# A change to a kernel

A Trainium2 kernel in raw Bass. Each change is traced through the code before it is run; then its result is given, and at the end why.

## The inputs

From the reference program:

~~~python
kernel_name = 'mk_recurrent_d2_jaxref_r8_2ba5a2'
~~~

The reference program's inputs, by name, type and shape:

~~~text
L0_attn_x: float32 [2, 1024, 128]
L0_attn_Wq: float32 [128, 128]
L0_attn_bq: float32 [128]
L0_attn_Wk: float32 [128, 128]
L0_attn_bk: float32 [128]
L0_attn_Wv: float32 [128, 128]
L0_attn_bv: float32 [128]
L0_attn_Wp: float32 [128, 128]
L0_attn_bp: float32 [128]
L0_attn_bias_table: float32 [249, 16]
L0_attn_temperature: float32 [1]
L0_ffn_router_w: float32 [8, 128]
L0_ffn_expert_bias: float32 [8]
L0_ffn_w1: float32 [8, 256, 128]
L0_ffn_w3: float32 [8, 256, 128]
L0_ffn_w2: float32 [8, 128, 256]
L0_ffn_sw1: float32 [2, 256, 128]
L0_ffn_sw3: float32 [2, 256, 128]
L0_ffn_sw2: float32 [2, 128, 256]
L1_attn_W_Q: float32 [128, 128]
L1_attn_W_K: float32 [128, 128]
L1_attn_W_V: float32 [128, 128]
L1_attn_W_O: float32 [128, 128]
L1_ffn_ln1_w: float32 [128]
L1_ffn_ln1_b: float32 [128]
L1_ffn_ln2_w: float32 [128]
L1_ffn_ln2_b: float32 [128]
L1_ffn_smha_sim: float32 [128, 8]
L1_ffn_smha_gates: float32 [8]
L1_ffn_q_proj: float32 [8, 128, 128]
L1_ffn_k_proj: float32 [8, 128, 128]
L1_ffn_v_proj: float32 [8, 128, 128]
L1_ffn_o_proj: float32 [8, 128, 128]
L1_ffn_moe_sim: float32 [128, 8]
L1_ffn_moe_gates: float32 [8]
L1_ffn_w1: float32 [8, 128, 128]
L1_ffn_w2: float32 [8, 128, 128]
~~~

## The kernel

This version passes the check below. Parts that the changes do not touch are left out, as marked.

~~~python
import math
from contextlib import ExitStack
import concourse.bass as bass
from concourse import mybir
F32 = mybir.dt.float32
BF16 = mybir.dt.bfloat16
F32R = mybir.dt.float32r
ALU = mybir.AluOpType
ACT = mybir.ActivationFunctionType
AX = mybir.AxisListType
P = 128
C = 128
BATCH, SEQ = 2, 1024
TOK = BATCH * SEQ
NT = TOK // P
NC = TOK // 512
HEADS, HD = 16, 8
HG = 4
NG = HEADS // HG
GROUPS = BATCH * NG
KT = SEQ // P
PARTS = 3
PAIRS = HG // 2
HALVES = 2 * GROUPS
ROWS = 6 * HD
# ... lines 26 to 28 left out
RINGS, LEAD_RING = (3, 4), 2
# ... lines 30 to 34 left out
LEAD_FROM, LEAD_REST = 10, 8
# ... lines 36 to 68 left out
def lead_parts(first):
    parts, n = [[] for _ in range(LEAD_FROM)] + [[]], 0
    for what in first:
        if what[0] in ("S", "M") and n == 2:
            parts.append([])
            n = 0
        n += what[0] == "S"
        parts[-1].append(what)
    return parts
# ... lines 78 to 80 left out
TAIL = [(HALVES - 2, i) for i in range(4)] + [(HALVES - 1, i) for i in range(8)]
AHEAD = 16
def stands_before(layer, H, stream, ends):
    if layer == 0:
        upto = min(LEAD_SCORES + SCORES_A_HALF * H, KT * HG * 2 * HALVES // 2)
        return [n for n, what in enumerate(stream) if what[0] == "S"][upto - 1] + 1
    return [n for n, what in enumerate(stream) if what[0] == "S"][ends[0] + 14 - 1] + 1
def s_stream(layer):
    stream, late, ends = [], [], []
    for H in range(HALVES):
        for n, what in enumerate(s_units(layer, H)):
# ... lines 92 to 96 left out
        if layer == 1 and H == 0:
            stream += [("K", H), ("M", H)]
            continue
        late += [("K", H, COMBINE_AFTER), ("M", H, MAX_AFTER[layer])]
# ... lines 101 to 103 left out
def second_of_pair(what):
    return what[0] == "S" and what[2] % 2 == 1
def two_halves(layer, H):
    return layer == 0 or H % 2 == 1
def cost(what):
    return what[5] + 60 if what[0] == "S" else 200
def even_steps(stream, first):
    at, plan = first, []
    for H in range(HALVES):
        here = []
        for i in range(len(t_steps(1, H))):
            count = HG if H else (8, 8, 8, 10)[i]
            n, step = 0, []
            while at < len(stream) and (n < count or stream[at][0] != "S"):
# ... lines 118 to 127 left out
def partners(step):
    count = sum(what[0] == "S" for what in step)
    wider = (count - HG) // 2
    slots, n = [[] for _ in range(HG)], 0
    room = [1 + 2 * (wider // HG + (j < wider % HG)) if count else 0 for j in range(HG)]
    j = 0
    for what in step:
# ... lines 135 to 138 left out
def s_plan(layer):
    stream, ends = s_stream(layer)
    if layer == 1:
        first = stands_before(1, 0, stream, ends)
        return stream[:first], even_steps(stream, first)
    marks = [min(stands_before(layer, H, stream, ends), len(stream)) if H + 1 < HALVES else len(stream) for H in range(HALVES)]
    plan = []
    for H in range(HALVES):
        part = stream[marks[H]:marks[H + 1] if H + 1 < HALVES else len(stream)]
        steps = t_steps(layer, H)
        t_total, total = sum(512 - off for _, off in steps), sum(cost(x) for x in part)
        here, done, i, t_done = [[] for _ in steps], 0, 0, 512 - steps[0][1]
        for what in part:
            while i < len(steps) - 1 and done * t_total >= total * t_done and not (layer == 0 and second_of_pair(what)):
                i += 1
                t_done += 512 - steps[i][1]
            here[i].append(what)
            done += cost(what)
        plan.append(here)
    return stream[:marks[0]], plan
def ring_of(layer):
    first, plan = s_plan(layer)
    place, n = {}, 0
    for what in first + [w for H in plan for step in H for w in step]:
# ... lines 163 to 166 left out
def ring_banks(layer, first, count):
    lead = sum(what[0] != "K" for what in first) if layer == 0 else 0
    banks = [U % (LEAD_RING if U < lead else RINGS[layer]) for U in range(count)]
    before = [max((V for V in range(U) if banks[V] == banks[U]), default=None) for U in range(count)]
    return banks, before
# ... lines 172 to 179 left out
CHAIN_0 = {"hs": 14, "stats": 15, "sqrt": 15, "norm": 16, "z": 17, "split": 19, "rows": 18, "logits": 19, "gate": 20, "comb": 21}
CHAIN_1 = {"hs": 22, "stats": 23, "sqrt": 23, "norm": 23, "z": 26, "split": 29, "rows": 28, "logits": 30, "gate": 31, "comb": 33}
# ... lines 182 to 198 left out
def block_net(nc, a, out):
    ctx = ExitStack()
    with ctx:
# ... lines 202 to 207 left out
        q_dram = [dram(f"q_dram{l}", (GROUPS * HG, ROWS, SEQ), BF16) for l in range(2)]
        k_dram = [dram(f"k_dram{l}", (GROUPS * HG, TROWS, SEQ), BF16) for l in range(2)]
        sum_dram = [dram(f"sum_dram{l}", (HALVES, HG, 512), F32) for l in range(2)]
        drev_dram = dram("drev_dram", (NG, HG, 2, PARTS, DREV), BF16)
        comb_dram = [dram(f"comb_dram{n}", (P, P), F32) for n in range(3)]
        PS = ctx.enter_context(nc.psum_tensor("PS", [P, 8 * 512], F32))
        def bank(n, lo=0, hi=512):
            return PS[:, n * 512 + lo:n * 512 + hi]
        xT = sb("xT", [P, TOK])
        xnT = sb("xnT", [P, TOK])
# ... lines 218 to 229 left out
        wq = sb("wq", [P, 2, C])
        wk = sb("wk", [P, 2, C])
# ... lines 232 to 283 left out
        ztok = at(40, 8).rearrange("p (t c) -> p t c", t=NT)
# ... lines 285 to 289 left out
        q32b, k32b = [at(16, 4), at(24, 4)], [at(20, 4), at(28, 4)]
        sum_rows = combT
        qspb = [bf(k, 6).rearrange("p (a t) -> p a t", a=PARTS) for k in (100, 112)]
        kspb = [bf(k, 6).rearrange("p (a t) -> p a t", a=PARTS) for k in (106, 118)]
        late_pairs = ((q32b[1], qspb[1]), (k32b[1], kspb[1]))
        first_stats = at(24, 1)[:, 0:6 * KT].rearrange("p (t n) -> p t n", t=KT)
# ... lines 296 to 353 left out
        z_ready = sem("z_ready")
        ss_ready, norm_ready = sem("ss_ready"), sem("norm_ready")
        tr_ps, tr_ev = sem("tr_ps"), sem("tr_ev")
        q_ps, k_ps, v_ps = sem("q_ps"), sem("k_ps"), sem("v_ps")
        q_ev, k_ev, v_ev = sem("q_ev"), sem("k_ev"), sem("v_ev")
        hi_done, rest_done, mid_done, split_done = sem("hi_done"), sem("rest_done"), sem("mid_done"), sem("split_done")
# ... lines 360 to 373 left out
        att = [{n: sem(f"{n}{l}") for n in (
            "ld0", "ld1", "ld2", "ld3", "m_ld",
            "ring_full", "ring_free", "st_ps", "e_done", "av_done", "o_ev", "mx_ready", "mp_ready", "v_staged",
            "sum_in", "sum_inv", "sum_out", "rb_in", "r_done", "pj_ps", "pj_ev")}
            for l in range(2)]
# ... lines 379 to 391 left out
        for l in range(2):
# ... lines 393 to 398 left out
            banks, before = ring_banks(l, first_part, count)
# ... lines 400 to 415 left out
        def steps_before(l, H):
            return sum(len(t_steps(l, K)) for K in range(H))
# ... lines 418 to 423 left out
        def turn_bank(what, lo=0, hi=512):
# ... lines 425 to 455 left out
        def store_qk(eng, l, b):
            if l == 1 and b == 1:
                eng.wait_ge(rest_done, 9)
            else:
                eng.wait_ge(split_done, 4 * l + 2 * b + 1)
# ... lines 461 to 466 left out
            if l == 1 and b == 1:
                eng.wait_ge(rest_done, 10)
            else:
                eng.wait_ge(split_done, 4 * l + 2 * b + 2)
# ... lines 471 to 478 left out
        def _(sp):
# ... lines 480 to 482 left out
            first = [(dst[:, 0, :], a[name]) for dst, name in ((wq, "L0_attn_Wq"), (wk, "L0_attn_Wk"), (wv, "L0_attn_Wv"))]
# ... lines 484 to 517 left out
            def max_rows(l, H):
# ... lines 519 to 522 left out
                for j in range(HG):
                    row, first = 64 * (j % 2) + ROWS, 12 * (PAIRS * (j % 2) + j // 2)
                    dst = Qs[l][G][row:row + PARTS, j // 2, 512 * h:512 * (h + 1)].rearrange("p (q t) -> p q t", t=P)
                    sp.dma_start(dst, mrow[first:first + 12, H % 2, :]).then_inc(A["m_ld"], 16)
# ... lines 527 to 616 left out
            sp.wait_ge(split_done, 4)
# ... lines 618 to 639 left out
            def rw_behind(H, *experts):
                sp.wait_ge(att[1]["st_ps"], HG * steps_before(1, H + 1))
# ... lines 642 to 645 left out
            sp.wait_ge(att[1]["st_ps"], HG * steps_before(1, HALVES))
# ... lines 647 to 650 left out
            sp.wait_ge(att[1]["r_done"], HALVES)
# ... lines 652 to 668 left out
        def _(pool):
# ... lines 670 to 699 left out
            def attention(l):
                A = att[l]
                pool.wait_ge(v_ev, 4 if l == 0 else 6)
                def stage(G):
                    if G >= 2:
                        pool.wait_ge(A["av_done"], steps_before(l, 2 * (G - 1)))
                    src = V[:, G, :, :].rearrange("p k (j c) -> p k j c", j=HG)
                    g.tensor_copy(Vst[:, G % 2, :, :, 0:HD], src).then_inc(A["v_staged"], 1)
                def max_parts(H):
# ... lines 709 to 721 left out
                    g.tensor_tensor(part[2], rest, part[1], ALU.subtract).then_inc(A["mp_ready"], 1)
                def normalise(H):
                    G, h = H // 2, H % 2
                    pool.wait_ge(A["rb_in"], 16 * (H + 1))
                    g.tensor_tensor(OT[:, G, 512 * h:512 * (h + 1)], Osb[:, h, :], RB[l][:, h, :], ALU.mult).then_inc(A["r_done"], 1)
# ... lines 727 to 747 left out
                for n, (src, dst) in enumerate(late_pairs):
                    pool.wait_ge(hi_done, 4 + 2 + n + 1)
                    g.tensor_tensor(src, src, dst[:, 0, :], ALU.subtract).then_inc(rest_done, 1)
                max_parts(0)
                for n, (src, dst) in enumerate(late_pairs):
                    pool.wait_ge(mid_done, 4 + 2 + n + 1)
                    g.tensor_tensor(dst[:, 2, :], src, dst[:, 1, :], ALU.subtract).then_inc(rest_done, 1)
# ... lines 755 to 767 left out
            def weights_split(n, half):
# ... lines 769 to 774 left out
                for k in (0, 256):
                    own.link(g.tensor_copy(hi[:, k:k + 256], w[:, k:k + 256]))
                    g.tensor_tensor(lo[:, k:k + 256], w[:, k:k + 256], hi[:, k:k + 256], ALU.subtract).then_inc(ew_split, 1)
# ... lines 778 to 781 left out
            own.link(g.memset(Vst[:, :, :, :, HD:HD + 1], 1.0))
            def weights_lo(q):
                pool.wait_ge(whi_made, q + 1)
                g.tensor_tensor(w_r[:, q % 2, 1, :], w13[:, q % 2, :], w_r[:, q % 2, 0, :], ALU.subtract).then_inc(wlo_made, 1)
            def gate_unit(k):
# ... lines 787 to 789 left out
                if routed(k):
# ... lines 791 to 793 left out
                    g.tensor_tensor(fu[:, k % 4, :], fu[:, k % 4, :], cwb[:, (e - 1) % 2, chunk(part_of(k))], ALU.mult).then_inc(g_made, 1)
            weights_lo(0)
            for c in range(NC):
                part = slice(512 * c, 512 * (c + 1))
                pool.wait_ge(xhi_made, c + 1)
                g.tensor_tensor(x_r[1][:, part], xnT[:, part], x_r[0][:, part], ALU.subtract).then_inc(xlo_made, 1)
            def rest_of_sums():
                pool.wait_ge(comb_stored, 16)
                own.link(g.memset(combT[:, :], 0.0))
                g.affine_select(out=combT[:, :], in_=combT[:, :], compare_op=ALU.not_equal, fill=1.0, base=-HD,
                                pattern=[[-32, HG], [0, 32]], channel_multiplier=1).then_inc(const_done, 1)
            attention(0)
            attention(1)
            pool.wait_ge(mw_hi, 1)
            w = fw[:, 4 * 1024:5 * 1024].rearrange("p (e c) -> p e c", e=EXP)
            g.tensor_tensor(w_e_lo[4], w, w_e_hi[4], ALU.subtract).then_inc(mw_split, 1)
            for c in range(NC):
                pool.wait_ge(n2hi_made, c + 1)
                g.tensor_tensor(n2_r[1][:, chunk(c)], xnT[:, chunk(c)], n2_r[0][:, chunk(c)], ALU.subtract).then_inc(n2lo_made, 1)
        @block.scalar
        def _(act):
            s = nc.scalar
            def copies(first, dst, count_from):
                for c in range(NC):
                    act.wait_ge(tr_ps, count_from + c + 1)
                    s.activation(dst(c), bank(first + c), ACT.Copy).then_inc(tr_ev, 1)
            def split_hi(l, b):
                part = slice(b * SEQ, (b + 1) * SEQ)
                pairs = ((q32b[b], qspb[b]), (k32b[b], kspb[b])) if l else (
                    (q32[:, part], qsp[:, :, part]), (k32[:, part], ksp[:, :, part]))
                for n, (src, dst) in enumerate(pairs):
                    act.wait_ge(q_ev if n == 0 else k_ev, 4 * l + 2 * b + 2)
                    s.activation(dst[:, 0, :], src, ACT.Copy).then_inc(hi_done, 1)
                for n, (src, dst) in enumerate(pairs):
                    act.wait_ge(rest_done, 4 * l + 2 * b + n + 1)
                    s.activation(dst[:, 1, :], src, ACT.Copy).then_inc(mid_done, 1)
            def rows_out(n, b_rows):
                act.wait_ge(rows_ps, n + 1)
                s.activation(lrow[n], bank(b_rows), ACT.Copy).then_inc(rows_ev, 1)
# ... lines 833 to 836 left out
            def attention(l, loads):
                A = att[l]
                def evac(H):
                    act.wait_ge(A["av_done"], steps_before(l, H + 1))
                    if H >= 2:
                        act.wait_ge(A["r_done"], H - 1)
                    s.activation(Osb[:, H % 2, :], bank(7), ACT.Copy).then_inc(A["o_ev"], 1)
                m = 0
                if -1 in loads:
                    loads[-1]()
                if l == 0:
                    for k in range(2, UNITS):
                        gate_half(k)
                    act.wait_ge(y_done, UNITS)
                    for c in range(NC):
                        s.activation(n1T[:, chunk(c)], bank(4 + c), ACT.Silu).then_inc(y_ev, 1)
                for H in range(HALVES):
                    if H in loads:
# ... lines 855 to 861 stand in the diff
                        for j in range(HG):
                            act.wait_ge(A["st_ps"], m + 1)
                            w = 512 - off
                            s.activation(Pr[:, m % 8, 0:w], st_bank(l, m, 0, w), ACT.Exp).then_inc(A["e_done"], 1)
                            m += 1
                        if H >= 1 and i == 0:
                            evac(H - 1)
                        if l == 1 and H == GATE_HALF + 2 and i == 1:
                            gate_exps(2)
                        if l == 1 and (H, i) in TAIL[:EXP]:
                            upper_part(TAIL.index((H, i)))
                evac(HALVES - 1)
            def upper_part(x):
                act.wait_ge(x_made, x + 1)
                wait_unit_used(act, x)
                s.activation(unit_x(x)[0], Xe[x % 2], ACT.Copy).then_inc(ehi_made, 1)
# ... lines 878 to 887 left out
            def weights_hi(q):
# ... lines 889 to 891 left out
                s.activation(w_r[:, q % 2, 0, :], w13[:, q % 2, :], ACT.Copy).then_inc(whi_made, 1)
# ... lines 893 to 902 left out
            copies(0, lambda c: xnT[:, 512 * c:512 * (c + 1)], 4)
            act.wait_ge(w_in, 16 * FIRST_LOADS)
            for b in range(BATCH):
                for c in (2 * b, 2 * b + 1):
                    act.wait_ge(k_ps, c + 1)
                    s.activation(k32[:, 512 * c:512 * (c + 1)], bank(c), ACT.Identity, bias=bk).then_inc(k_ev, 1)
# ... lines 909 to 911 left out
            for c in range(NC):
                part = slice(512 * c, 512 * (c + 1))
                s.activation(x_r[0][:, part], xnT[:, part], ACT.Copy).then_inc(xhi_made, 1)
# ... lines 915 to 927 left out
            attention(0, {
                2: second_batch, 3: lambda: next_group(0, 4, (2, 3)),
                4: lambda: next_group(0, 5, (0, 1)), 5: lambda: next_group(0, 5, (2, 3)),
                6: lambda: next_group(0, 6, (0, 1)), 7: lambda: next_group(0, 6, (2, 3)),
                8: lambda: next_group(0, 7, (0, 1)), 9: lambda: next_group(0, 7, (2, 3))})
            for b in range(BATCH):
# ... lines 934 to 942 stand in the diff
                s.activation(n1T[:, 512 * c:512 * (c + 1)], bank(4 + c), ACT.Identity, bias=ln_b[0], scale=ln_w[0]).then_inc(tr_ev, 1)
            act.wait_ge(tr_ev, 20)
            s.activation(zz.rearrange("p t c -> p (t c)"), n1T[:, :], ACT.Square).then_inc(sq_ready, 1)
            rows_out(1, 4)
            root_squares(1)
            def first_batch():
                act.wait_ge(qk_stored[1][0], 16 * 12)
                next_group(1, 2)
            def later_batch():
                act.wait_ge(z_ready, 12)
# ... lines 953 to 956 left out
            def last_rows():
                act.wait_ge(comb_stored, 32)
                act.wait_ge(att[1]["st_ps"], HG * steps_before(1, HALVES - 2))
# ... lines 960 to 965 left out
            attention(1, {
                -1: first_batch, 1: lambda: next_group(1, 3), 2: later_batch,
# ... lines 968 to 970 left out
                HALVES - 2: last_rows})
            def projected(c):
                act.wait_ge(att[1]["pj_ps"], c + 1)
                if c == 0:
                    act.wait_ge(att[1]["v_staged"], GROUPS)
                s.activation(sT1[:, 512 * c:512 * (c + 1)], bank((3, 7)[c % 2]), ACT.Copy).then_inc(att[1]["pj_ev"], 1)
            def second_qv(n):
                b, c, first = n // 2, n % 2, 4 * (n % 2)
                act.wait_ge(x_used, EXP * (n + 1))
                s.activation(qT[b][:, chunk(c)], bank(first), ACT.Copy, scale=1.0 / math.sqrt(C)).then_inc(x_ev, 1)
                s.activation(vT[b][:, chunk(c)], bank(first + 2), ACT.Copy).then_inc(x_ev, 1)
            for x in range(EXP, NC * EXP):
                upper_part(x)
                if x in (EXP, EXP + 1):
                    projected(x - EXP)
                if x == EXP + 1:
                    second_qv(0)
                if x == 2 * EXP + 1:
                    projected(2)
                    projected(3)
# ... lines 991 to 993 left out
            def chain(b, plan, n):
                if n == plan["hs"]:
                    for c in (2 * b, 2 * b + 1):
                        wait_turn(act, ("hs", c))
                        dst = xtok2[b][:, 4 * (c % 2):4 * (c % 2) + 4, :].rearrange("p t c -> p (t c)")
                        s.activation(dst, turn_bank(("hs", c)), ACT.Copy).then_inc(read_sem(("hs", c)), 1)
                    if b == 0:
                        act.wait_ge(fw_in, 16 * 6)
                        w = fw[:, 4 * 1024:5 * 1024].rearrange("p (e c) -> p e c", e=EXP)
                        s.activation(w_e_hi[4], w, ACT.Copy).then_inc(mw_hi, 1)
                if n == plan["sqrt"]:
# ... lines 1005 to 1007 left out
                if n == plan["z"]:
                    for c in (2 * b, 2 * b + 1):
                        wait_turn(act, ("z", c))
                        s.activation(xnT[:, chunk(c)], turn_bank(("z", c)), ACT.Identity, bias=ln_b[1], scale=ln_w[1])\
# ... lines 1012 to 1014 left out
                    s.activation(zz2[b], xnT[:, b * SEQ:(b + 1) * SEQ], ACT.Square).then_inc(sq_ready, 1)
                if n == plan["split"]:
                    act.wait_ge(o1_ps, 4)
                    for c in (2 * b, 2 * b + 1):
                        s.activation(n2_r[0][:, chunk(c)], xnT[:, chunk(c)], ACT.Copy).then_inc(n2hi_made, 1)
                if n == plan["rows"]:
                    wait_turn(act, ("rows", b))
                    s.activation(lrow2[b], turn_bank(("rows", b)), ACT.Copy).then_inc(read_sem(("rows", b)), 1)
# ... lines 1023 to 1027 left out
            for i in range(STEPS):
                if (i - VALUES_AT - 1) % 4 == 0 and 0 <= (i - VALUES_AT - 1) // 4 < NC:
                    n = (i - VALUES_AT - 1) // 4
                    act.wait_ge(o1_ps, n + 1)
                    s.activation(attnT[:, chunk(n)], bank(6), ACT.Copy).then_inc(o1_ev, 1)
# ... lines 1033 to 1040 left out
                if 2 <= i < TILES + 2:
# ... lines 1042 to 1045 left out
                    for part in range(1 + half):
# ... lines 1047 to 1049 left out
                        s.activation(PT[half][:, k0:k1, (qt % 4) * P:(qt % 4 + 1) * P],
                                     turn_bank(what, 0, (k1 - k0) * P).rearrange("p (k q) -> p k q", q=P), ACT.Copy).then_inc(read_sem(what), 1)
                chain(0, CHAIN_0, i)
                chain(1, CHAIN_1, i)
            for b in range(BATCH):
                for u in range(2 * EXP):
                    U = 16 * b + u
# ... lines 1057 to 1067 left out
            for c in range(NC):
                act.wait_ge(fin_ps, c + 1)
                s.activation(otok[:, 4 * c:4 * c + 4, :].rearrange("p t c -> p (t c)"), bank(c), ACT.Copy).then_inc(fin_ev, 1)
        @block.vector
        def _(dve):
# ... lines 1073 to 1075 left out
            def layer_norm(n, src, dst, ready=None):
# ... lines 1077 to 1090 left out
                for t in range(NT):
                    ins = v.tensor_scalar(dst[:, t, :], src[:, t, :], mean[:, t:t + 1], rs[:, t:t + 1], ALU.subtract, ALU.mult)
                    if t % 4 == 3:
                        ins.then_inc(z_ready, 1)
# ... lines 1095 to 1107 left out
            def scaled(b, n, src, dst):
# ... lines 1109 to 1111 left out
                for t in range(KT * b, KT * (b + 1)):
                    ins = v.tensor_scalar(dst[:, t, :], src[:, t, :], small[:, 0, t:t + 1], small[:, 2, t:t + 1], ALU.subtract, ALU.mult)
                    if t % 4 == 3:
                        ins.then_inc(z_ready, 1)
            def batch_norm(b, st):
                for c in (2 * b, 2 * b + 1):
                    dve.wait_ge(tr_ps, 8 + 4 * b + c % 2 + 1)
                    v.tensor_copy(xtok[:, 4 * c:4 * c + 4, :].rearrange("p t c -> p (t c)"), bank(row_bank(c))).then_inc(tr_ev, 1)
                dve.wait_ge(tr_ev, 8 + 4 * b + 2)
                moments(b, st, xtok)
                scaled(b, 2 + 2 * b, xtok, ztok)
                dve.wait_ge(z_ready, 4 * b + 6)
                moments(b, st, ztok)
            def normal_again(b):
                scaled(b, 3 + 2 * b, ztok, zz)
            def split_rest(l, b):
                part = slice(b * SEQ, (b + 1) * SEQ)
                pairs = ((q32b[b], qspb[b]), (k32b[b], kspb[b])) if l else (
                    (q32[:, part], qsp[:, :, part]), (k32[:, part], ksp[:, :, part]))
                for n, (src, dst) in enumerate(pairs):
                    dve.wait_ge(hi_done, 4 * l + 2 * b + n + 1)
                    v.tensor_tensor(src, src, dst[:, 0, :], ALU.subtract).then_inc(rest_done, 1)
                for n, (src, dst) in enumerate(pairs):
                    dve.wait_ge(mid_done, 4 * l + 2 * b + n + 1)
                    v.tensor_tensor(dst[:, 2, :], src, dst[:, 1, :], ALU.subtract).then_inc(split_done, 1)
# ... lines 1137 to 1160 left out
            def gate_shift(n):
# ... lines 1162 to 1172 left out
                v.tensor_tensor(gated[:, :, :], src[:, :, :], per_token(small[:, 7, tokens(n)], n), ALU.subtract).then_inc(gx_ready, 1)
            def gate_weights(n):
# ... lines 1175 to 1181 left out
                v.tensor_tensor(comb[:, :, :].rearrange("p e t -> p t e"), gated[:, :, :], per_token(small[:, 9, tokens(n)], n),
                                ALU.mult).then_inc(comb_ready, 1)
# ... lines 1184 to 1199 left out
            def gate_logits(n):
# ... lines 1201 to 1205 left out
                own.link(v.tensor_tensor(lg[:, :, :], raw, per_token(gl[:, n, 128:144], n), ALU.mult))
                own.link(v.tensor_tensor(lg[:, :, :], lg[:, :, :], per_expert(gl[:, n, 144:152], n), ALU.mult))
                own.link(v.tensor_tensor(lg[:, :, :], lg[:, :, :], per_expert(erow[:, n, :], n), ALU.subtract))
# ... lines 1209 to 1216 left out
            def second_logits(b):
# ... lines 1218 to 1223 left out
                own.link(v.tensor_tensor(lg[:, :, :], raw, per_token(part[:, 64:72], n), ALU.mult))
                own.link(v.tensor_tensor(lg[:, :, :], lg[:, :, :], per_expert(part[:, 72:80], n), ALU.mult))
                own.link(v.tensor_tensor(lg[:, :, :], lg[:, :, :], per_expert(erow[:, 2, :], n), ALU.subtract))
# ... lines 1227 to 1230 left out
            def second_stats(b):
# ... lines 1232 to 1240 left out
                own.link(v.tensor_scalar(m_, d_, 0.5, None, ALU.mult))
                own.link(v.tensor_tensor(d_, st[:, :, 1], st[:, :, 4], ALU.subtract))
                own.link(v.scalar_tensor_tensor(d_, d_, 0.25, d_, ALU.mult, ALU.mult))
                own.link(v.tensor_tensor(v_, st[:, :, 2], st[:, :, 5], ALU.add))
                own.link(v.scalar_tensor_tensor(v_, v_, 1.0 / C, d_, ALU.mult, ALU.add))
                v.tensor_scalar(v_, v_, LN_EPS, None, ALU.add).then_inc(var_ready, 1)
            def second_norm(b):
# ... lines 1248 to 1250 left out
                for t in range(KT):
                    n = KT * b + t
                    ins = v.tensor_scalar(ztok2[b][:, t, :], xtok2[b][:, t, :], small[:, 0, n:n + 1], small[:, 2, n:n + 1], ALU.subtract, ALU.mult)
                    if t % 4 == 3:
                        ins.then_inc(z_ready, 1)
# ... lines 1256 to 1270 left out
            def unit(x, end):
                if x < end:
                    if x == 0:
                        dve.wait_ge(att[1]["av_done"], steps_before(1, HALVES - 2))
                    if x >= 2:
                        dve.wait_ge(elo_made, x - 1)
                    unit_rows(dve, x)
                    tok = chunk(x // EXP)
                    v.tensor_tensor(Xe[x % 2], n1T[:, tok], rwb[x % EXP][:, tok], ALU.mult).then_inc(x_made, 1)
                if x >= 1 and x != EXP or x == end:
# ... lines 1281 to 1287 stand in the diff
                        if what[0] == "K":
                            H = what[1]
                            par = H % 2
                            if two_halves(l, H):
                                dve.wait_ge(A["ring_free"], last_s(l, H))
                                v.tensor_tensor(mneg[:, par, :], mx[:, par, 0, :], mx[:, par, 1, :], ALU.min).then_inc(A["mx_ready"], 1)
                            continue
                        U = place[l][what]
# ... lines 1296 to 1321 left out
                for H in range(HALVES):
                    for i in range(len(t_steps(l, H))):
# ... lines 1324 to 1329 left out
                        if l == 1 and H == GATE_HALF + 1 and i == 6:
                            gate_shift(1)
                        if l == 1 and H == GATE_HALF + 3 and i == 0:
                            gate_weights(1)
                        sequence(unit_plan[l][H][i])
                        if l == 1 and (H, i) in TAIL[:EXP + 1]:
# ... lines 1336 to 1341 stand in the diff
            layer_norm(1, xtok, ztok, x_ready)
            dve.wait_ge(w_in, 16 * FIRST_LOADS)
            own.link(v.tensor_scalar(qscale, temp, 0.1, 10.0, ALU.max, ALU.min))
            own.link(v.tensor_scalar(qscale, qscale, math.sqrt(C), None, ALU.mult))
            own.link(v.reciprocal(qscale, qscale))
            dve.wait_ge(router_in, 32)
            own.link(v.memset(dfull[:, :], 0.0))
            own.link(v.tensor_scalar(dfull[:, DREV - 1 - REL:DREV - 1], tblr[:, :], tblr[:, 0:1], qscale[0:HEADS, :],
                                     ALU.subtract, ALU.mult))
            own.link(v.tensor_copy(dpart[:, 0, :], dfull[:, :]))
            own.link(v.tensor_tensor(dfull[:, :], dfull[:, :], dpart[:, 0, :], ALU.subtract))
            own.link(v.tensor_copy(dpart[:, 1, :], dfull[:, :]))
            v.tensor_tensor(dpart[:, 2, :], dfull[:, :], dpart[:, 1, :], ALU.subtract).then_inc(setup_done, 1)
            def values(l, first):
                for c in range(NC):
# ... lines 1357 to 1359 left out
                    src = bank(first + c).rearrange("p (k g c) -> p k g c", k=4, g=NG)
# ... lines 1361 to 1365 left out
            for b in range(BATCH):
                for c in (2 * b, 2 * b + 1):
                    dve.wait_ge(q_ps, c + 1)
                    v.tensor_scalar(q32[:, 512 * c:512 * (c + 1)], bank(4 + c), bq, qscale, ALU.add, ALU.mult).then_inc(q_ev, 1)
                split_rest(0, b)
# ... lines 1371 to 1376 left out
            def ffn_unit(k):
# ... lines 1378 to 1381 left out
                v.tensor_tensor(fu[:, k % 4, :], bank(3), ft[:, k % 2, :], ALU.mult).then_inc(u_made, 1)
# ... lines 1383 to 1386 left out
            gate_shift(0)
            ffn_unit(2)
            gate_weights(0)
            ffn_unit(3)
            gate_out(0)
            dve.wait_ge(gate_exp, 1)
# ... lines 1393 to 1399 stand in the diff
                dve.wait_ge(y_ev, c + 1)
                own.link(v.scalar_tensor_tensor(n1T[:, part], bank(c), bp, n1T[:, part], ALU.add, ALU.mult))
                v.tensor_tensor(xT[:, part], xT[:, part], n1T[:, part], ALU.add).then_inc(att[0]["pj_ev"], 1)
            def normalised(b):
                for c in (2 * b, 2 * b + 1):
                    dve.wait_ge(tr_ps, 10 + 4 * b + c % 2 + 1)
                    v.tensor_copy(xnT[:, 512 * c:512 * (c + 1)], bank((0, 4)[b] + c % 2)).then_inc(tr_ev, 1)
# ... lines 1407 to 1432 stand in the diff
            normal_again(1)
            batch_values(1)
            invert_sums = attention(1)
            def values_back(b):
                for c in range(2):
                    dve.wait_ge(vt_ps, b * 2 + c + 1)
                    v.tensor_copy(vtok[b][:, 4 * c:4 * c + 4, :].rearrange("p k c -> p (k c)"), value_bank(b, c)).then_inc(vt_ev, 1)
            dve.wait_ge(att[1]["av_done"], steps_before(1, HALVES))
# ... lines 1441 to 1443 left out
            for x in range(EXP, NC * EXP + 1):
                unit(x, NC * EXP)
                if x == EXP + 1:
                    invert_sums(HALVES - 1)
# ... lines 1448 to 1456 left out
            for i in range(STEPS):
                if i in SUMS_AT:
                    n = SUMS_AT[i]
                    dve.wait_ge(ox_used, EXP * (n + 1))
                    v.tensor_tensor(hsT[:, chunk(n)], bank(7), xnT[:, chunk(n)], ALU.add).then_inc(hs_ev, 1)
# ... lines 1462 to 1467 left out
                if 1 <= i <= TILES:
# ... lines 1469 to 1472 left out
                    v.tensor_scalar(P1[q % 2][:, 0:w], P1[q % 2][:, 0:w], small[:, 6, q:q + 1], None, ALU.mult).then_inc(s1_p, 1)
                for n, e in MULTIPLY.get(i, ()):
# ... lines 1475 to 1478 left out
                    v.tensor_tensor(Xo[:, x % 4, :], attnT[:, chunk(n)], rwb[e][:, chunk(n)], ALU.mult).then_inc(ox_made, 1)
                chain(0, CHAIN_0, i)
                chain(1, CHAIN_1, i)
            for b in range(BATCH):
                for u in range(2 * EXP):
# ... lines 1484 to 1490 left out
                    v.tensor_tensor(gg[:, U % 4, :], ga[:, U % 4, :], rwb[e][:, chunk(2 * b + c)], ALU.mult).then_inc(i_g, 1)
# ... lines 1492 to 1494 left out
            for c in range(NC):
                part = slice(512 * c, 512 * (c + 1))
                dve.wait_ge(fin_silu, c + 1)
                own.link(v.tensor_tensor(hsT[:, part], hsT[:, part], sT1[:, part], ALU.mult))
                v.tensor_tensor(hsT[:, part], hsT[:, part], xT[:, part], ALU.add).then_inc(fin_x, 1)
        @block.tensor
        def _(pe):
            def mm(out_, lhsT, rhs, start=True, stop=True):
                return nc.tensor.matmul(out_, lhsT, rhs, start=start, stop=stop)
            def split_mm(out_, w, x, start=True, stop=True):
                mm(out_, w[0], x[0], start=start, stop=False)
                mm(out_, w[0], x[1], start=False, stop=False)
                return mm(out_, w[1], x[0], start=False, stop=stop)
            def transposes(src, first, ready, chunks=range(NC)):
                for c in chunks:
                    ready(c)
                    for k in range(4):
                        ins = nc.tensor.transpose(bank(first + c, P * k, P * (k + 1)), src(4 * c + k), ident[:, :])
                    ins.then_inc(tr_ps, 1)
            def project_qk(l, q_first, k_first, ready):
                for b in range(BATCH):
                    for w, first, done in ((wq, q_first, q_ps), (wk, k_first, k_ps)):
                        for c in (2 * b, 2 * b + 1):
                            ready(c)
                            mm(bank(first + c), w[:, l, :], xnT[:, 512 * c:512 * (c + 1)]).then_inc(done, 1)
# ... lines 1520 to 1547 left out
            def attention(l):
# ... lines 1549 to 1571 left out
                def add_in_turn(adds, done):
                    for n in range(len(adds[0])):
                        for dst, weights, moving in (adds[0][n], adds[1][n]):
                            ins = mm(dst, weights, moving, start=False, stop=n == len(adds[0]) - 1)
                            if n == len(adds[0]) - 1:
                                ins.then_inc(done, 1)
# ... lines 1578 to 1580 left out
                def ring_unit(what):
                    if what[0] == "K":
                        return
                    U = place[l][what]
# ... lines 1585 to 1616 left out
                    if what[0] == "M":
                        mm(bank(ring_bank[l][U], 0, P)[0:48, :], mparts[:, what[1] % 2, :], identb[:, :]).then_inc(A["ring_full"], 1)
# ... lines 1619 to 1640 left out
                def st_main(H, i, j, alone):
# ... lines 1642 to 1644 left out
                    if m >= ST_BANKS[l]:
                        pe.wait_ge(A["e_done"], m - ST_BANKS[l] + 1)
# ... lines 1647 to 1663 left out
                def both(H, i, j, what):
# ... lines 1665 to 1672 left out
                    keys, queries = st_adds(H, i, j, st_bank(l, m)), s_adds(what, dst)
                    ins = st_main(H, i, j, not keys)
                    if not keys:
                        ins.then_inc(A["st_ps"], 1)
                    wait_ring(U)
                    ins = s_main(what, dst, not queries)
                    if not queries:
                        ins.then_inc(A["ring_full"], 1)
                    for n in range(2):
                        for adds, done in ((keys, A["st_ps"]), (queries, A["ring_full"])):
                            if adds:
                                dst, weights, moving = adds[n]
                                ins = mm(dst, weights, moving, start=False, stop=n == 1)
                                if n == 1:
                                    ins.then_inc(done, 1)
                def av_step(H, i):
                    steps = t_steps(l, H)
                    kt, off = steps[i]
                    G = H // 2
                    n = steps_before(l, H) + i
                    pe.wait_ge(A["e_done"], HG * (n + 1))
# ... lines 1694 to 1699 left out
                    for j in range(HG):
                        ins = mm(PS[32 * j:32 * (j + 1), 7 * 512 + off:8 * 512], Vst[:, G % 2, kt, j, :],
                                 Pr[:, (HG * n + j) % 8, 0:512 - off], start=i == 0, stop=i == len(steps) - 1)
# ... lines 1703 to 1717 left out
                else:
                    for what in first_units[l][:AHEAD]:
                        ring_unit(what)
                    pe.wait_ge(k_ev, 8)
                    pe.wait_ge(v_ev, 8)
                    transposes(lambda t: zz[:, t, :], 4, lambda c: pe.wait_ge(z_ready, (7, 8, 11, 12)[c]))
                    for what in first_units[l][AHEAD:]:
                        ring_unit(what)
                    pe.wait_ge(tr_ev, 20)
# ... lines 1727 to 1729 left out
                for H in range(HALVES):
                    pe.wait_ge(A["m_ld"], 64 * (H + 1))
                    for i in range(len(t_steps(l, H))):
                        todo = unit_plan[l][H][i]
                        n = len(todo)
                        slots = partners(todo) if l else [todo[n * j // HG:n * (j + 1) // HG] for j in range(HG)]
                        for j in range(HG):
                            behind = slots[j]
                            if l and behind and behind[0][0] == "S":
                                both(H, i, j, behind[0])
                                behind = behind[1:]
                            else:
                                st_step(H, i, j)
                            if j == 2 and before:
                                av_step(*before)
                            for what in behind:
                                ring_unit(what)
# ... lines 1747 to 1777 stand in the diff
                        t = KT * b + 4 * c + k
                        ins = mm(bank((0, 6)[b] + c, P * k, P * (k + 1)), xnT[:, t * P:(t + 1) * P], wv[:, 1, :])
                    ins.then_inc(v_ps, 1)
            def expert_unit(x, projections=range(3)):
                n, e = x // EXP, x % EXP
                if 0 in projections:
# ... lines 1784 to 1792 left out
            def project_out(l, c, dst):
# ... lines 1794 to 1796 left out
                for g in range(NG):
                    ins = mm(dst, wo[:, l, g, :], OT[:, (c // 2) * NG + g, 512 * (c % 2):512 * (c % 2 + 1)],
# ... lines 1799 to 1802 left out
            transposes(lambda t: ztok[:, t, :], 0, lambda c: pe.wait_ge(z_ready, c + 1))
            pe.wait_ge(w_in, 16 * FIRST_LOADS)
            project_qk(0, 4, 0, lambda c: pe.wait_ge(tr_ev, 4 + c + 1))
            project_v(0, 4, lambda c: pe.wait_ge(q_ev, c + 1))
            pe.wait_ge(k_ev, 4)
            pe.wait_ge(router_in, 32)
            gate_rows(0, xnT, 0, 1)
            def columns(k, first):
                return slice(first + 128 * (k % 2), first + 128 * (k % 2) + 128)
# ... lines 1812 to 1825 left out
            def down_product(k):
                if routed(k):
                    pe.wait_ge(g_made, gated_before(k) + 1)
                else:
                    pe.wait_ge(u_made, k + 1)
                e = expert_of(k)
                if k % (2 * NC) == 0:
                    pe.wait_ge(w2_in[e % 4], 16 * (e // 4 + 1))
                mm(bank(4 + part_of(k)), w2[:, e % 4, columns(k, 0)], fu[:, k % 4, :], start=e == 0 and k % 2 == 0,
# ... lines 1835 to 1854 stand in the diff
            queries_keys(1)
            pe.wait_ge(q_ev, 8)
            token_values(1)
            pe.wait_ge(v_ev, 6)
            attention(1)
            def value_transposes(b):
# ... lines 1861 to 1864 left out
            for x in range(EXP, NC * EXP):
                if x == EXP:
                    project_out(1, 0, bank(3))
                    pe.wait_ge(att[1]["o_ev"], HALVES)
                    project_out(1, 1, bank(7))
                    pe.wait_ge(att[1]["e_done"], HG * steps_before(1, HALVES))
# ... lines 1871 to 1888 left out
            def scores(i):
# ... lines 1890 to 1894 left out
                for k0 in range(0, w, 512):
                    k1 = min(w, k0 + 512)
                    ins = mm(PS[:, lo + k0:lo + k1], qT[b][:, qt * P:(qt + 1) * P], kT[b][:, k0:k1], stop=k1 != w)
                ins = mm(PS[:, lo + w - P:lo + w], identb[:, :], mask_qk[:, :], start=False)
# ... lines 1899 to 1909 left out
            def attended(n):
# ... lines 1911 to 1919 left out
                for kt in range(4 * half + 4):
                    off = max(0, kt - 4 * half) * P
                    ins = mm(bank(6, off, 512), vtok[b][:, kt, :], PT[half][:, kt, off:512], start=kt == 0, stop=kt == 4 * half + 3)
                ins.then_inc(o1_ps, 1)
            def second_chain(b, plan, n):
# ... lines 1925 to 1932 left out
                if n == plan["z"]:
                    for c in (2 * b, 2 * b + 1):
                        pe.wait_ge(z_ready, 12 + c + 1)
# ... lines 1936 to 1949 left out
                if n == plan["logits"]:
# ... lines 1951 to 1956 left out
                    mm(turn_bank(what, free, free + EXP), ones[:, :], simsq[:, 1, :]).then_inc(turn_full, 1)
# ... lines 1958 to 1964 left out
            for i in range(STEPS):
# ... lines 1966 to 1973 left out
                for n, e in MULTIPLY.get(i - 1, ()):
# ... lines 1975 to 1978 left out
                    mm(bank(7), fwo[:, e, :], Xo[:, x % 4, :], start=e == 0, stop=e == EXP - 1).then_inc(ox_used, 1)
# ... lines 1980 to 1986 left out
            for b in range(BATCH):
                pe.wait_ge(n2lo_made, 2 * (b + 1))
                for u in range(2 * EXP + MOE_LAG):
# ... lines 1990 to 1997 left out
                    if u >= MOE_LAG:
# ... lines 1999 to 2003 left out
                        mm(bank(6 + c), fw2[:, e, :], gg[:, D % 4, :], start=e == 0, stop=e == EXP - 1).then_inc(i_used, 1)
# ... lines 2005 to 2040 left out
~~~

## The check

Each version is built for the chip and then run in the instruction-level simulator with its race detector on. The run must end, and the outputs must be finite and agree with the reference within bounds. A version can fail by a data race, a semaphore race, a deadlock, NaN or inf, wrong values, a read of memory that it has not written, or a refusal by the build. The simulator fills memory that was never written with NaN and refuses most reads of bytes that still belong to an earlier tile. The race detector takes semaphore waits and drains, with what follows from them, as order. Queue order serves between TensorE's matmuls and transposes, except in the row-tile case below; on another engine it does not order a compute instruction's write after an earlier compute instruction's read, whatever the distance. It also counts as data races, when nothing orders them, two engines on one PSUM bank and 32-partition quadrant, reads included; two matmuls from different row tiles of one tiling mode into one bank and quadrant; and two Pool instructions in which different Q7 cores both read or both write the same 16 partitions, the cores being counted from each operand's start partition. A wait on an engine's compute instruction covers its earlier compute instructions. Most reads of SBUF or PSUM bytes last written under another tensor's name are refused, padding included.

## Change 1, to the kernel above

~~~diff
--- before.py
+++ after.py
@@ -855,7 +855,7 @@
                         loads[H]()
                     for i, (kt, off) in enumerate(t_steps(l, H)):
                         n = steps_before(l, H) + i
-                        if l == 0 and H == HALVES - 1 and i == 6:
+                        if l == 0 and H == HALVES - 2 and i == 6:
                             batch_root(0, 2)
                         if n >= 2:
                             act.wait_ge(A["av_done"], n - 1)
@@ -934,9 +934,11 @@
                 if b:
                     batch_root(1, 4)
                 batch_root(b, 3 + 2 * b)
+                if b == 0:
+                    continue
                 for c in range(2):
-                    act.wait_ge(k_ps, 4 + 2 * b + c + 1)
-                    s.activation(k32b[b][:, 512 * c:512 * (c + 1)], bank((6, 4)[b] + c), ACT.Copy).then_inc(k_ev, 1)
+                    act.wait_ge(k_ps, 6 + c + 1)
+                    s.activation(k32b[1][:, 512 * c:512 * (c + 1)], bank(4 + c), ACT.Copy).then_inc(k_ev, 1)
                 split_hi(1, b)
             for c in range(NC):
                 act.wait_ge(tr_ps, 16 + c + 1)
@@ -1281,7 +1283,7 @@
                     hi, lo = unit_x(x - 1)
                     dve.wait_ge(ehi_made, x)
                     v.tensor_tensor(lo, Xe[(x - 1) % 2], hi, ALU.subtract).then_inc(elo_made, 1)
-            def attention(l):
+            def attention(l, behind=None):
                 A = att[l]
                 def sequence(units):
                     for what in units:
@@ -1336,6 +1338,8 @@
                             unit(TAIL.index((H, i)), EXP)
                         if H >= 1 and i == sum_step(l, H):
                             invert(H - 1)
+                        if behind and H >= HALVES - 2:
+                            behind(KT * (H - HALVES + 2) + i)
                 return invert
             def x_ready(c):
                 dve.wait_ge(x_in[c], 16)
@@ -1393,7 +1397,6 @@
             own.link(v.tensor_scalar(gl[:, 0, 0:2 * EXP], gl[:, 0, 0:2 * EXP], 1.0, None, ALU.add))
             own.link(v.reciprocal(erow[:, 1:3, :].rearrange("p a e -> p (a e)"), gl[:, 0, 0:2 * EXP]))
             v.tensor_tensor(simsq[:, :, :], router[:, 1:3, 0:EXP], router[:, 1:3, 0:EXP], ALU.mult).then_inc(setup_done, 1)
-            attention(0)
             def projected(c):
                 dve.wait_ge(att[0]["pj_ps"], c + 1)
                 part = slice(512 * c, 512 * (c + 1))
@@ -1407,26 +1410,49 @@
             def queries(b):
                 for c in range(2):
                     dve.wait_ge(q_ps, 4 + 2 * b + c + 1)
-                    v.tensor_scalar(q32b[b][:, 512 * c:512 * (c + 1)], bank((4, 6)[b] + c), 1.0 / math.sqrt(HD), None, ALU.mult).then_inc(q_ev, 1)
+                    v.tensor_scalar(q32b[b][:, 512 * c:512 * (c + 1)], bank(((2, 0), (6, 7))[b][c]), 1.0 / math.sqrt(HD), None, ALU.mult).then_inc(q_ev, 1)
             def batch_values(b):
                 dve.wait_ge(att[0]["v_staged"], GROUPS)
                 for c in range(2):
                     dve.wait_ge(v_ps, 4 + 2 * b + c + 1)
                     dst = V[:, b * NG:(b + 1) * NG, 4 * c:4 * c + 4, :].rearrange("p g k c -> p k g c")
                     v.tensor_copy(dst, bank((0, 6)[b] + c).rearrange("p (k g c) -> p k g c", k=4, g=NG)).then_inc(v_ev, 1)
-            projected(0)
-            projected(1)
-            batch_norm(0, first_stats)
-            normalised(0)
-            normal_again(0)
+            def keys():
+                for c in range(2):
+                    dve.wait_ge(k_ps, 4 + c + 1)
+                    v.tensor_copy(k32b[0][:, 512 * c:512 * (c + 1)], bank((1, 2)[c])).then_inc(k_ev, 1)
+            def split_alone(n):
+                src, dst = ((q32b[0], qspb[0]), (k32b[0], kspb[0]))[n]
+                dve.wait_ge((q_ev, k_ev)[n], 6)
+                v.tensor_copy(dst[:, 0, :], src).then_inc(hi_done, 1)
+                dve.wait_ge(hi_done, 5 + n)
+                v.tensor_tensor(src, src, dst[:, 0, :], ALU.subtract).then_inc(rest_done, 1)
+                dve.wait_ge(rest_done, 5 + n)
+                v.tensor_copy(dst[:, 1, :], src).then_inc(mid_done, 1)
+                dve.wait_ge(mid_done, 5 + n)
+                v.tensor_tensor(dst[:, 2, :], src, dst[:, 1, :], ALU.subtract).then_inc(split_done, 1)
+            def first_batch(n):
+                if n in (4, 5):
+                    projected(n - 4)
+                if n == 5:
+                    batch_norm(0, first_stats)
+                if n == KT:
+                    normalised(0)
+                if n == KT + 1:
+                    queries(0)
+                if n == KT + 2:
+                    keys()
+                    split_alone(0)
+                if n == KT + 3:
+                    batch_values(0)
+                    split_alone(1)
+            attention(0, first_batch)
             dve.wait_ge(last_sums, 1)
             own.link(v.reciprocal(RB[0][:, 1, :], bank(3)))
             v.tensor_tensor(OT[:, GROUPS - 1, 512:1024], Osb[:, 1, :], RB[0][:, 1, :], ALU.mult).then_inc(last_norm, 1)
+            normal_again(0)
             projected(2)
-            queries(0)
-            split_rest(1, 0)
             projected(3)
-            batch_values(0)
             batch_norm(1, stats[:, KT:NT, :])
             normalised(1)
             queries(1)
@@ -1747,31 +1773,43 @@
                             if l == 1 and (H, i) in TAIL[2:EXP + 2] and j != 2:
                                 expert_unit(TAIL.index((H, i)) - 2, {0: (0,), 1: (1,), 3: (2,)}[j])
                         before = (H, i)
-                        if l == 0 and H == HALVES - 1:
-                            first_projection(i)
+                        if l == 0 and H >= HALVES - 2:
+                            first_batch(KT * (H - HALVES + 2) + i)
                 av_step(*before)
                 pe.wait_ge(A["ring_free"], n_units[l])
-            def first_projection(i):
-                if i == 0:
+            def first_batch(n):
+                if n == 1:
                     pe.wait_ge(att[0]["ring_free"], n_units[0])
                     pe.wait_ge(att[0]["r_done"], HALVES // 2)
-                if i < 4:
-                    c = i // 2
-                    for g in (2 * (i % 2), 2 * (i % 2) + 1):
+                if 1 <= n < 5:
+                    c, g0 = (n - 1) // 2, 2 * ((n - 1) % 2)
+                    for g in (g0, g0 + 1):
                         ins = mm(bank(c), wo[:, 0, g, :], OT[:, g, 512 * c:512 * (c + 1)], start=g == 0, stop=g == NG - 1)
-                    if i % 2:
+                    if g0:
                         ins.then_inc(att[0]["pj_ps"], 1)
-                if i in (3, 4):
-                    token_rows(i - 3)
+                if n in (4, 5):
+                    token_rows(n - 4)
+                if n == KT:
+                    transposes(lambda t: ztok[:, t, :], 0, lambda c: pe.wait_ge(z_ready, 4 + c + 1), (0, 1))
+                if n == KT + 1:
+                    pe.wait_ge(tr_ev, 12)
+                    queries_keys(0, (0,))
+                if n == KT + 2:
+                    pe.wait_ge(q_ev, 5)
+                    queries_keys(0, (1,))
+                if n == KT + 3:
+                    pe.wait_ge(k_ev, 5)
+                    token_values(0)
             def token_rows(c):
                 pe.wait_ge(att[0]["pj_ev"], c + 1)
                 transposes(lambda t: xT[:, t * P:(t + 1) * P], row_bank(c) - c, nothing, (c,))
             def nothing(c):
                 pass
-            def queries_keys(b):
-                for w, first, done in ((wq, (4, 6)[b], q_ps), (wk, (6, 4)[b], k_ps)):
+            def queries_keys(b, parts=(0, 1)):
+                for n in parts:
+                    w, banks, done = (wq, ((2, 0), (6, 7))[b], q_ps) if n == 0 else (wk, ((1, 2), (4, 5))[b], k_ps)
                     for c in range(2):
-                        mm(bank(first + c), w[:, 1, :], xnT[:, 1024 * b + 512 * c:1024 * b + 512 * (c + 1)]).then_inc(done, 1)
+                        mm(bank(banks[c]), w[:, 1, :], xnT[:, 1024 * b + 512 * c:1024 * b + 512 * (c + 1)]).then_inc(done, 1)
             def token_values(b):
                 for c in range(2):
                     for k in range(4):
@@ -1835,20 +1873,15 @@
                    stop=e == FFN_SEQ - 1 and k % 2 == 1).then_inc(y_done, 1)
             pe.wait_ge(v_ev, 4)
             attention(0)
-            transposes(lambda t: ztok[:, t, :], 0, lambda c: pe.wait_ge(z_ready, 4 + c + 1), (0, 1))
             pe.wait_ge(att[0]["o_ev"], HALVES)
-            pe.wait_ge(tr_ev, 10)
+            pe.wait_ge(att[0]["e_done"], HG * steps_before(0, HALVES))
             pe.wait_ge(const_done, 2)
             mm(bank(3), sum_rows[:, :], Osb[:, 1, :]).then_inc(last_sums, 1)
+            pe.wait_ge(k_ev, 6)
             project_out(0, 2, bank(2))
-            pe.wait_ge(tr_ev, 12)
-            pe.wait_ge(att[0]["e_done"], HG * steps_before(0, HALVES))
-            queries_keys(0)
             project_out(0, 3, bank(3))
-            token_values(0)
             token_rows(2)
             token_rows(3)
-            pe.wait_ge(q_ev, 6)
             transposes(lambda t: ztok[:, t, :], 2, lambda c: pe.wait_ge(z_ready, 6 + c + 1), (2, 3))
             pe.wait_ge(tr_ev, 16)
             pe.wait_ge(k_ev, 6)
~~~

### Trace

1. The hunks in order.
- ACT attention: `batch_root(0, 2)` moves from half 15, step 6 to half 14, step 6 (layer 0).
- ACT after attention(0): for b = 0 the `k32b` copy and `split_hi(1, 0)` go. b = 1 keeps banks 4, 5 and `k_ps` 7, 8.
- DVE `attention(l, behind=None)`: calls `behind(KT * (H - HALVES + 2) + i)` in halves 14 and 15.
- DVE top level: `attention(0)` moves below the helpers. `projected(0/1)`, `batch_norm(0)`, `normalised(0)`, `queries(0)`, `keys()`, `split_alone` and `batch_values(0)` go inside it. `queries` uses banks (2, 0) and (6, 7), `keys` uses (1, 2).
- PE attention: `first_batch(n)` runs for halves 14 and 15. Its wait on `ring_free` for all units now stands at n == 1. Transposes, `queries_keys(0, ...)` and `token_values(0)` are called at n = 8 to 11.
- PE after attention(0): the moved calls vanish, and the waits are rearranged around banks 2 and 3.

2. ACT first. `batch_root(0, 2)` needs the variance that DVE's `batch_norm(0, ...)` makes, now called at n = 5 (half 14, step 5). ACT asks at half 14, step 6. DVE's part needs `projected` and `tr_ps` from PE at n = 4 and 5, so this chain runs through steps 4 to 6 of half 14. The body of `batch_root` is left out. Nothing printed turns the chain into a cycle, provided PE gets through its n = 1 block.

3. Semaphore counts of the moved split. Layer 0 leaves `hi_done`, `rest_done`, `mid_done` and `split_done` at 4. `split_alone(0)` makes each 5 and `split_alone(1)` makes each 6, each step waiting for its own value. Pool's late pairs wait for `hi_done` 7 and 8, which ACT's `split_hi(1, 1)` makes after `q_ev` 8. `store_qk(1, 0)` waits for 5 and 6 of `split_done`. Here the numbers agree.

4. `k_ev`: ACT makes 1 to 4, DVE's `keys` makes 5 and 6, ACT makes 7 and 8. ACT's later copies wait for `k_ps` 7, which comes from `queries_keys(1)`, after PE's `pe.wait_ge(k_ev, 6)`. Different increments therefore cannot meet one wait here. `q_ev` 5 and 6 come from `queries(0)`, and PE's `pe.wait_ge(q_ev, 5)` precedes the overwriting of bank 2 by key chunk 1. `tr_ev` reaches 10 in `batch_norm` and 12 in `normalised`, which is PE's wait at n = 9.

5. Bank reuse on PE. At n = 9, queries go to banks 2 and 0. Bank 0 held the transposed chunk 0, read by `normalised` before `tr_ev` 12. At n = 10, keys go to 1 (also read by then) and 2 (`q_ev` 5). At n = 11, `token_values(0)` writes bank 0 and bank 1. Bank 1 is covered by `k_ev` 5. Bank 0 held query chunk 1, read by DVE as `q_ev` 6, and DVE runs `keys()` after `queries(0)`, so `k_ev` 5 covers that earlier read. These hold.

6. The remaining PE matter is the moved ring wait. Question: have all ring units been issued when PE stands at n == 1? The lines are:
`if n == 1:` / `pe.wait_ge(att[0]["ring_free"], n_units[0])`, reached from `first_batch(KT * (H - HALVES + 2) + i)` after step i = 1 of H = 14. Before the change the same wait stood after step 0 of H = 15.

7. Which units fall in which half? In `s_plan(0)`, `marks` has 16 entries. For H = 15, `H + 1 < HALVES` is false, so `marks[15] = len(stream)` and plan[15] is empty. That explains why the old wait was safe. For H = 14, `part = stream[marks[14]:marks[15]]`, which runs to the end of the stream.

8. How far can marks[14] reach? `stands_before(0, H, ...)` returns the index just after S unit number `upto`, and `upto` is at most `KT * HG * 2 * HALVES // 2` = 8 * 4 * 2 * 16 // 2 = 512. So marks[14] is at most one past an S unit, whatever the left-out `LEAD_SCORES` and `SCORES_A_HALF` are. In `s_stream`, `late += [("K", H, COMBINE_AFTER), ("M", H, MAX_AFTER[layer])]` stands after half H's own S loop. For H = 15 no S follows, so K15 and M15 must come after the last S. Both are therefore in plan[14]. The flush lines (101 to 103) are left out, but they cannot put M15 before S units already appended.

9. Which step of half 14 takes M15? The smallest part is [K15, M15]. Costs are 200 each, so total = 400. Layer 0 has eight steps (the new code needs n = 4, 5 in half 14 and n = 8 in half 15); taking them full width, `t_total` = 4096 and `t_done` starts at 512.
- K15: done = 0, and 0 >= 400 * 512 is false, so it goes into step 0. Then done = 200.
- M15: 200 * 4096 = 819200. Against 400 * 512 = 204800 it is true, so i = 1. 400 * 1024 = 409600 gives i = 2. 400 * 1536 = 614400 gives i = 3. 400 * 2048 = 819200, equal, gives i = 4. 400 * 2560 = 1024000 is greater, so it stops.
M15 lands in step 4. Any more units in the part raise (total - 200) / total and push M15 later, never before step 4.

10. Does M15 count in `n_units[0]` and `ring_free`? `ring_unit` returns at once for "K". For "M" it takes `U = place[l][what]`, writes `bank(ring_bank[l][U], 0, P)` and increments `ring_full`. `ring_banks` likewise counts everything but K. The definition of `n_units` is left out, yet the close of attention waits for `ring_free` at `n_units[l]` as the whole ring. M15 is its last unit.

11. Run PE: half 14, step 0 issues its units, step 1 issues its units (none is M15), then `first_batch(1)` waits for `ring_free` to count M15. DVE can release M15 only after PE's matmul into the ring. That matmul is issued by the same PE queue in step 4 or later, behind the wait. Nothing else can raise the count. The Trainium skill says engines have their own instruction streams and meet only through semaphores, so PE stays there.

12. The others follow. DVE's sequence at step 4 waits for M15's `ring_full`, ACT waits for `st_ps` of step 2, and SP has no max rows of half 15 to load. No queue moves.

13. Weighing: the counts in steps 3 to 5 agree, so no race is seen. The self-blocking wait in step 11 is met on every schedule and before the new bank uses of half 15. The uncertainty is the left-out construction of `unit_plan` and `n_units`. The forecast is that the run deadlocks in half 14 of layer 0, with PE on `ring_free`.

Verdict before the run: it deadlocks (chance of passing: 14 in 100).

### Result

The version deadlocked.

~~~text
DeadlockException: Deadlock detected!
simulate(): machine quiescent with 21 timeline(s) still parked — deadlock:
  core 0 I-1123: parked on SemWait { wait: SyncWait { sync_type: semaphore, id: 185, ant_name: Some("rb_in0"), wait_mode: sem_ge_imm, wait_value: Some(240), wait_reg: None }, receive_overhead_ns: 35 }
  core 0 I-12284: parked on SemWait { wait: SyncWait { sync_type: semaphore, id: 174, ant_name: Some("ring_free0"), wait_mode: sem_ge_imm, wait_value: Some(528), wait_reg: None }, receive_overhead_ns: 12 }
  core 0 I-2769: parked on SemWait { wait: SyncWait { sync_type: semaphore, id: 175, ant_name: Some("st_ps0"), wait_mode: sem_ge_imm, wait_value: Some(457), wait_reg: None }, receive_overhead_ns: 8 }
[cut]
~~~

## Trying a fix

Step 11 found it: `ring_free0` 528 is PE's wait at n == 1, ahead of M15. `st_ps0` 457 is 4 * (112 + 2) + 1, half 14's step 2, never issued. `rb_in0` 240 is Pool's normalise(14). The wait belongs after step 7, when all units are issued.

~~~diff
--- before.py
+++ after.py
@@ -856,5 +856,5 @@
                     for i, (kt, off) in enumerate(t_steps(l, H)):
                         n = steps_before(l, H) + i
-                        if l == 0 and H == HALVES - 2 and i == 6:
+                        if l == 0 and H == HALVES - 1 and i == 4:
                             batch_root(0, 2)
                         if n >= 2:
@@ -1433,16 +1433,16 @@
                 v.tensor_tensor(dst[:, 2, :], src, dst[:, 1, :], ALU.subtract).then_inc(split_done, 1)
             def first_batch(n):
-                if n in (4, 5):
-                    projected(n - 4)
-                if n == 5:
+                if n == KT + 3:
+                    projected(0)
+                    projected(1)
                     batch_norm(0, first_stats)
-                if n == KT:
+                if n == KT + 4:
                     normalised(0)
-                if n == KT + 1:
+                if n == KT + 5:
                     queries(0)
-                if n == KT + 2:
+                if n == KT + 6:
                     keys()
                     split_alone(0)
-                if n == KT + 3:
+                if n == KT + 7:
                     batch_values(0)
                     split_alone(1)
@@ -1779,24 +1779,25 @@
                 pe.wait_ge(A["ring_free"], n_units[l])
             def first_batch(n):
-                if n == 1:
+                if n == KT - 1:
                     pe.wait_ge(att[0]["ring_free"], n_units[0])
                     pe.wait_ge(att[0]["r_done"], HALVES // 2)
-                if 1 <= n < 5:
-                    c, g0 = (n - 1) // 2, 2 * ((n - 1) % 2)
+                if KT - 1 <= n < KT + 3:
+                    c, g0 = (n - KT + 1) // 2, 2 * ((n - KT + 1) % 2)
                     for g in (g0, g0 + 1):
                         ins = mm(bank(c), wo[:, 0, g, :], OT[:, g, 512 * c:512 * (c + 1)], start=g == 0, stop=g == NG - 1)
                     if g0:
                         ins.then_inc(att[0]["pj_ps"], 1)
-                if n in (4, 5):
-                    token_rows(n - 4)
-                if n == KT:
+                if n == KT + 3:
+                    token_rows(0)
+                    token_rows(1)
+                if n == KT + 4:
                     transposes(lambda t: ztok[:, t, :], 0, lambda c: pe.wait_ge(z_ready, 4 + c + 1), (0, 1))
-                if n == KT + 1:
+                if n == KT + 5:
                     pe.wait_ge(tr_ev, 12)
                     queries_keys(0, (0,))
-                if n == KT + 2:
+                if n == KT + 6:
                     pe.wait_ge(q_ev, 5)
                     queries_keys(0, (1,))
-                if n == KT + 3:
+                if n == KT + 7:
                     pe.wait_ge(k_ev, 5)
                     token_values(0)
~~~

At n = KT - 1 every layer 0 unit has been issued, so the count 528 can be reached. PE, DVE and ACT keep their mutual order: rows at n = 11, root before step 4 of half 15, transposes at 12, values at 15. All counts stay. The risk is a fault that the deadlock hid, above all a reuse of SBUF behind left-out lines, now that DVE works during half 15; the later placement only eases that. Chance of passing: 66 in 100.

The patched version passed the check.

The run confirms that the patched version neither blocks nor races in the simulator; it was not run on a chip. The patch cures the fault: PE issues all ring units before it waits for them. It gives up part of the change: in half 14 only the wait and the first two projection matmuls remain, and the rest stands in half 15. The spacing of the shifted calls was not tested hunk by hunk.

## Why change 1 failed

A queue must issue every unit of its own that a wait counts before it makes that wait. The rule comes from in-order issue: what stands behind the wait cannot raise the count. Before the change, `first_projection(0)` waited after step 0 of half 15. `marks[15]` is the end of the stream, so half 15 has no units of its own and all of them were issued by then.

The wait is in the program itself, and the Trainium skill's page on hangs lists unsatisfiable semaphore waits as a cause, so a chip would hang too (not run).

The trace in hindsight. The forecast of the trace was right. Steps 7 to 11 decided it, and they hold.

Step 9 takes the steps at full width, and `t_steps` is not printed; 457 fits eight steps a half but does not show their width. Steps 8 and 10 rest on left-out lines for the order of the flush and for `n_units`; the 528, which fits 512 S units plus 16 M units, supports the second. Step 12's place for DVE, "at step 4", is a guess, since its stall depends on which units stand in steps 2 and 3.

The counts of steps 3 and 4 and the bank order of step 5 are supported by the pass of the patched version, in the simulator only. It keeps them, but makes the same calls at later values of n.

To carry over. When a wait for a whole ring is moved to an earlier step, work out from the plan where the last unit is issued. If the same queue issues any unit behind the wait, it blocks itself.
